# A change to a kernel

A Trainium2 kernel in raw Bass. Each change is traced through the code before it is run; then its result is given, and at the end why.

## The inputs

From the reference program:

~~~python
kernel_name = 'mk_adj_resnorm_d2_adj_r2_885b19'
~~~

The reference program's inputs, by name, type and shape:

~~~text
x: float32 [16, 512, 128]
adj: float32 [16, 512, 512]
L0_gnn_w_se: float32 [3, 128]
L0_gnn_b_se: float32 [3]
L0_gnn_conv1_w: float32 [128, 128, 1]
L0_gnn_bn1_g: float32 [128]
L0_gnn_bn1_b: float32 [128]
L0_gnn_bn1_m: float32 [128]
L0_gnn_bn1_v: float32 [128]
L0_gnn_conv2_w: float32 [128, 128, 17]
L0_gnn_bn2_g: float32 [128]
L0_gnn_bn2_b: float32 [128]
L0_gnn_bn2_m: float32 [128]
L0_gnn_bn2_v: float32 [128]
L0_gnn_w_msg: float32 [128, 128]
L0_gnn_b_msg: float32 [128]
L0_gnn_w_ih: float32 [384, 256]
L0_gnn_b_ih: float32 [384]
L0_gnn_w_hh: float32 [384, 128]
L0_gnn_b_hh: float32 [384]
L1_gnn_W1: float32 [5, 128, 256]
L1_gnn_b1: float32 [5, 256]
L1_gnn_W2: float32 [5, 256, 128]
L1_gnn_b2: float32 [5, 128]
L1_gnn_fusion_w: float32 [5]
~~~

## The kernel

This version passes the check below. Parts that the changes do not touch are left out, as marked.

~~~python
import numpy as np
import concourse.bass as bass
from concourse import mybir
from contextlib import ExitStack
B, N, D = 16, 512, 128
TAPS = 17
PAD = (TAPS - 1) // 2
EPS = 1e-5
GROUPS = [list(range(25)), [0, 1, 2, 3, 4, 5, 6, 7, 8], [0, 9, 10, 11, 12, 13, 14],
          [6, 7, 8, 12, 13, 14], [3, 4, 5, 9, 10, 11]]
HID = 256
GN = 25
SLOT = 32
PAIRS = B // 2
GSIZE = [2 * len(g) for g in GROUPS]
GOFF = [sum(GSIZE[:g]) for g in range(len(GROUPS))]
CC = sum(GSIZE)
NG = len(GROUPS)
CH = N // D
# ... lines 20 to 41 left out
C_SEL = 0
C_SELT = C_SEL + CC
C_SAME = C_SELT + 64
C_G5 = C_SAME + CC
C_G5T = C_G5 + NG
C_ID = C_G5T + CC
C_ROW = C_ID + D
C_ONE = C_ROW + 3
C_MH = C_ONE + 1
NCONST = C_MH + 8
# ... lines 52 to 63 left out
    for side, rows in enumerate(dist_rows()):
# ... lines 65 to 69 left out
def gnn_kernel(nc, xT, adjT, consts, vecs, w_rows, b_rows, w_c1, w_c2, w_ih, w_hh, w_msg, b_msg,
# ... lines 71 to 77 left out
    with ctx:
        def sb(name, shape, dt=fp32):
            return ctx.enter_context(nc.sbuf_tensor(name, shape, dt))
        def sem(name):
            return ctx.enter_context(nc.semaphore(name))
        def full(ap):
            return ap.bitcast(fp32)
        cst = sb("cst", [128, NCONST])
        vec = sb("vec", [128, NV])
        brow = sb("brow", [64, 1])
# ... lines 88 to 101 left out
        P_VE, P_RS, P_S1, P_S2, P_T1, P_T2, P_A1, P_A2, P_R, P_Z, P_RH, P_ZH = 0, 2, 4, 5, 6, 7, 8, 9, 10, 11, 12, 13
        xin = [sb(f"xin{p}", [128, N]) for p in range(2)]
        xkeep = [sb(f"xkeep{p}", [128, N]) for p in range(2)]
# ... lines 105 to 111 stand in the diff
        ph_h = [sb(f"ph_h{p}", [128, 3, PH], fp32r) for p in range(2)]
        ph_l = [sb(f"ph_l{p}", [128, 3, PH], fp32r) for p in range(2)]
        am = sb("am", [128, CH, N])
        am_h = sb("am_h", [128, CH, N], fp32r); am_l = sb("am_l", [128, CH, N], fp32r)
        mt = sb("mt", [128, N])
        m_h = [sb(f"m_h{p}", [128, N], fp32r) for p in range(2)]
        m_l = [sb(f"m_l{p}", [128, N], fp32r) for p in range(2)]
        n_h = sb("n_h", [128, N], fp32r); n_l = sb("n_l", [128, N], fp32r)
# ... lines 120 to 123 left out
        yn = sb("yn", [128, CH, D]); st = sb("st", [128, CH, 6]); mv = sb("mv", [128, CH, 2]); base = sb("base", [128, CH + 1]); rs = sb("rs", [128, CH + 1])
        yo = [sb(f"yo{p}", [128, CH, D]) for p in range(2)]
        x1 = sb("x1", [64, PAIRS, D])
        bd = sb("bd", [64, PAIRS, 64])
        ac = sb("ac", [CC, PAIRS, CC])
        dg = sb("dg", [CC, 4, PAIRS])
        dinv = sb("dinv", [CC, PAIRS])
        fw = sb("fw", [CC, NG]); fs = sb("fs", [CC, 4]); fe = sb("fe", [CC, NG]); wcol = sb("wcol", [CC, 1])
        b2g = sb("b2g", [NG, D]); b2r = sb("b2r", [CC, D])
        gw1 = sb("gw1", [128, NG, HID]); gw2 = sb("gw2", [128, NG, 2, D]); gb1 = sb("gb1", [128, NG, 2])
        ring = [ctx.enter_context(nc.psum_tensor(f"ring{i}", [128, N], fp32)) for i in range(2)]
        p_bc = ctx.enter_context(nc.psum_tensor("p_bc", [128, N], fp32))
        p_a = ctx.enter_context(nc.psum_tensor("p_a", [128, N], fp32))
        p_r, p_z, p_gi, p_gh = [ctx.enter_context(nc.psum_tensor(n, [128, N], fp32)) for n in ("p_r", "p_z", "p_gi", "p_gh")]
        s_cst = sem("s_cst"); s_small = sem("s_small"); s_w1d = sem("s_w1d"); s_w2d = sem("s_w2d"); s_wgd = sem("s_wgd")
        s_gd = sem("s_gd"); s_bdd = sem("s_bdd"); s_zero = sem("s_zero")
        s_prm = sem("s_prm"); s_pow = sem("s_pow"); s_wsum = sem("s_wsum")
        s_w1s = sem("s_w1s"); s_wohi = sem("s_wohi"); s_wolo = sem("s_wolo"); s_wgs = sem("s_wgs")
        s_bdi = sem("s_bdi"); s_sel1m = sem("s_sel1m"); s_sel1 = sem("s_sel1"); s_acm = sem("s_acm"); s_ac = sem("s_ac")
        s_deg = sem("s_deg"); s_dg = sem("s_dg"); s_dpow = sem("s_dpow"); s_dinv = sem("s_dinv")
        s_fw = sem("s_fw"); s_fe = sem("s_fe"); s_wcol = sem("s_wcol"); s_b2m = sem("s_b2m"); s_b2r = sem("s_b2r")
        s_x = [sem(f"s_x{p}") for p in range(2)]
        s_adj = [sem(f"s_adj{p}") for p in range(2)]
        s_xh = sem("s_xh"); s_xl = sem("s_xl"); s_xk = sem("s_xk")
        s_rows = sem("s_rows"); s_u = sem("s_u"); s_ab = sem("s_ab"); s_val = sem("s_val"); s_valh = sem("s_valh")
        s_left = sem("s_left"); s_right = sem("s_right")
        s_c1 = sem("s_c1"); s_h1 = sem("s_h1"); s_pho = sem("s_pho"); s_phd = sem("s_phd"); s_phh = sem("s_phh"); s_phl = sem("s_phl")
        s_msg = sem("s_msg"); s_mt = sem("s_mt"); s_mh = sem("s_mh"); s_ml = sem("s_ml")
        s_d = [sem(f"s_d{c}") for c in range(CH)]; s_e = [sem(f"s_e{c}") for c in range(CH)]
        s_am = [sem(f"s_am{c}") for c in range(CH)]; s_amh = sem("s_amh"); s_aml = sem("s_aml")
        s_bc = sem("s_bc"); s_a = sem("s_a"); s_ca = sem("s_ca"); s_cu = sem("s_cu"); s_cv = sem("s_cv"); s_ch = sem("s_ch"); s_cl = sem("s_cl")
        s_nmp = sem("s_nmp"); s_nh = sem("s_nh"); s_nl = sem("s_nl")
# ... lines 156 to 166 stand in the diff
        sel1 = part(wc2, 0, 64, CC)
        xs, ag = part(adj[0], 0, CC, D), part(adj[0], PAIRS * D, CC, D)
# ... lines 169 to 301 stand in the diff
                eng.wait_ge(semaphore, n)
        def batches(eng, step):
            step(0, 0, lambda k: k)
            step(1, 1, lambda k: 1 + k)
            with eng.Fori(1, PAIRS - 1) as i:
                for p in range(2):
                    known = {}
                    def count(k, p=p, known=known):
# ... lines 310 to 320 left out
        def static(b, value):
            return isinstance(b, int) and b == value
        S_ROWS, S_C1, S_MSG, S_T, S_NMP, S_D0 = 0, 1, 2, 3, 4, 5
        def bank(p, k):
            return ring[(9 * p + k) % 2]
        GATE = {"r": 0, "z": 1, "n": 2}
        @block.sync
        def _(sp):
# ... lines 329 to 338 left out
            sp.dma_start(wg[:, 0:2, :], w_ih[:, :, :]).then_inc(s_wgd, 16)
            sp.dma_start(wg[:, 2, :], w_hh[:, :]).then_inc(s_wgd, 16)
            sp.dma_start(xin[1][:], xT[1, :, :]).then_inc(s_x[1], 16)
            sp.wait_ge(s_zero, 4)
            for q in range(2):
                sp.dma_start(bd[SLOT * q:SLOT * q + GN, :, SLOT * q:SLOT * q + GN],
                             adjT[q::2, 0:GN, 0:GN].rearrange("j m n -> m j n")).then_inc(s_bdd, 16)
            sp.dma_start(fw[:], g_fw[:, :].to_broadcast([CC, NG])).then_inc(s_gd, 16)
            sp.dma_start(b2g[:], g_b2[:, :]).then_inc(s_gd, 16)
            sp.dma_start(gb1[:], g_b1[:, :, :]).then_inc(s_gd, 16)
            sp.dma_start(gw1[:], g_w1.rearrange("g p h -> p g h")).then_inc(s_gd, 16)
            sp.dma_start(gw2[:], g_w2.rearrange("g (h p) o -> p g h o", p=128)).then_inc(s_gd, 16)
            sp.dma_start(adj[1][:], adjT[1, :, :].rearrange("(c p) n -> p c n", p=128)).then_inc(s_adj[1], 16)
            def step(b, p, n):
                if not (static(b, B - 2) or static(b, B - 1)):
                    after(sp, s_xl, n(1)); after(sp, s_xh, n(1)); after(sp, s_xk, n(1)); after(sp, s_msg, n(1))
                    sp.dma_start(xin[p][:], xT[b + 2, :, :]).then_inc(s_x[p], 16)
                    after(sp, s_am[CH - 1], n(1))
                    sp.dma_start(adj[p][:], adjT[b + 2, :, :].rearrange("(c p) n -> p c n", p=128)).then_inc(s_adj[p], 16)
                if not static(b, 0):
                    store(b - 1, 1 - p, n(0))
            def store(b, p, count):
                after(sp, s_yo, count)
# ... lines 362 to 374 stand in the diff
                return nc.tensor.matmul(out_, w, x, start=start, stop=stop, skip_group_check=True)
            def mm3(out_, w_h, w_l, v_h, v_l, start=True, stop=True):
                mm(out_, w_h, v_h, start, False)
                mm(out_, w_h, v_l, False, False)
                return mm(out_, w_l, v_h, False, stop)
            def rows(p, n, k):
                after(pe, s_xh, n(k + 1)); after(pe, s_xl, n(k + 1))
                mm3(bank(1 - p, S_ROWS)[:], wrow_h[:], wrow_l[:], x_h[p][:], x_l[p][:]).then_inc(s_rows, 1)
            def conv1(p, n, k):
                mm3(bank(1 - p, S_C1)[:], wc1_h[:], wc1_l[:], x_h[p][:], x_l[p][:]).then_inc(s_c1, 1)
# ... lines 385 to 388 left out
            def dist(p, c):
                mm(bank(1 - p, S_D0 + c)[:], left[:, D * c:D * c + D], right[:]).then_inc(s_d[c], 1)
# ... lines 391 to 393 left out
            pe.wait_ge(s_u, 1); pe.wait_ge(s_w1d, 48)
# ... lines 395 to 409 left out
            def gate(out_, name, source, v_h, v_l, start, stop):
                cols = slice(D * GATE[name], D * GATE[name] + D)
# ... lines 412 to 416 left out
            def adjacency(stage):
# ... lines 418 to 430 left out
                else:
# ... lines 432 to 435 left out
                    mm(p_z[0:CC, 0:D], cst[0:NG, C_G5T:C_G5T + CC], b2g[:]).then_inc(s_b2m, 1)
            def step(b, p, n):
                q = 1 - p
                more = not static(b, B - 1)
                after(pe, s_phh, n(1)); after(pe, s_phl, n(1))
                after(pe, s_cu, n(0))
                if static(b, 0):
                    pe.wait_ge(s_wohi, 1); pe.wait_ge(s_wolo, 1)
# ... lines 444 to 449 stand in the diff
                if static(b, 0):
                    pe.wait_ge(s_wohi, 2); pe.wait_ge(s_wolo, 2)
# ... lines 452 to 457 stand in the diff
                    after(pe, s_u, n(2))
                    msg(q, n, 1)
                if not static(b, 0):
                    after(pe, s_y2, n(0))
                    if more:
# ... lines 463 to 466 left out
                after(pe, s_ca, n(0))
                if static(b, 0):
                    pe.wait_ge(s_wohi, 3); pe.wait_ge(s_wolo, 3)
# ... lines 470 to 475 stand in the diff
                else:
                    after(pe, s_e[2], n(1))
                for c in range(CH):
                    cols = slice(D * c, D * c + D)
                    last = mm3(bank(p, S_NMP)[:], m_h[p][:, cols], m_l[p][:, cols], am_h[:, c, :], am_l[:, c, :],
                               c == 0, c == CH - 1)
                last.then_inc(s_nmp, 1)
                if more:
                    after(pe, s_left, n(2)); after(pe, s_right, n(2))
                    if static(b, 0):
                        after(pe, s_h1, n(2))
                    after(pe, s_yn, n(0))
                    dist(q, 0)
# ... lines 489 to 494 stand in the diff
                after(pe, s_nh, n(1)); after(pe, s_nl, n(1))
                if more:
                    dist(q, 1)
                gate(p_r, "r", 1, n_h, n_l, False, False)
                if more:
                    after(pe, s_e[0], n(2))
                    dist(q, 2)
                gate(p_z, "z", 1, n_h, n_l, False, False)
                after(pe, s_tt, n(0)); gate(p_gi, "n", 1, n_h, n_l, True, False).then_inc(s_gn, 1)
                if more:
                    after(pe, s_e[1], n(2))
                    dist(q, 3)
                after(pe, s_ch, n(1)); after(pe, s_cl, n(1))
                gate(p_r, "r", 0, c_h, c_l, False, True).then_inc(s_gr, 1)
# ... lines 509 to 526 stand in the diff
                  scale=prm[:, P_S1:P_S1 + 1]).then_inc(s_h1, 1)
                after(act, s_h1, n(k + 1)); after(act, s_phl, n(k)); after(act, s_phh, n(k))
                A(ph[:, 0, :], h1[:, 1::2], ACT.Copy).then_inc(s_pho, 1)
            def keep_x(p, n, k):
                after(act, s_ya, n(k - 1)); after(act, s_cu, n(k - 1))
                A(xkeep[p][:], xin[p][:], ACT.Copy).then_inc(s_xk, 1)
            def msg_high(p, n, k):
                after(act, s_mt, n(k + 1)); after(act, s_nmp, n(k - 1))
                A(m_h[p][:], mt[:], ACT.Relu).then_inc(s_mh, 1)
            def exps(p, n, k, c):
                after(act, s_d[c], n(k + 1)); after(act, s_amh, n(k)); after(act, s_aml, n(k))
                A(am[:, c, :], bank(1 - p, S_D0 + c)[:], ACT.Exp).then_inc(s_e[c], 1)
            act.wait_ge(s_w2d, 16)
            A(wo_h[:], wc2[:, 1::2, :], ACT.Copy).then_inc(s_wohi, 1)
# ... lines 541 to 546 left out
            A(we_h[:], wc2[:, 0::2, :], ACT.Copy).then_inc(s_wohi, 1)
# ... lines 548 to 559 left out
            def candidate(n, k):
                after(act, s_tt, n(k + 1)); after(act, s_yb, n(k))
                A(nn[:], tt[:], ACT.Tanh, bias=vec[:, V_IN:V_IN + 1]).then_inc(s_nn, 1)
            def step(b, p, n):
                q = 1 - p
                more = not static(b, B - 1)
                if static(b, 0):
                    act.wait_ge(s_wolo, 2)
                    for h in range(2):
                        act.wait_ge(s_sel1m, h + 1)
                        A(sel1[:, pairs(h), :], banked((p_r, p_z)[h], 64, CC), ACT.Copy).then_inc(s_sel1, 1)
# ... lines 571 to 575 left out
                A(am_h[:], am[:], ACT.Copy).then_inc(s_amh, 1)
# ... lines 577 to 581 left out
                if not static(b, 0):
                    node_rows(p, n, -1)
                if more:
# ... lines 585 to 594 stand in the diff
                after(act, s_gr, n(1)); after(act, s_gg, n(0))
                A(rt[:], p_r[:], ACT.Tanh, bias=prm[:, P_RH:P_RH + 1], scale=0.5).then_inc(s_rt, 1)
# ... lines 597 to 605 stand in the diff
            nc.gpsimd.memset(bd[:], 0.0).then_inc(s_zero, 1)
            nc.gpsimd.memset(x1[:], 0.0).then_inc(s_zero, 1)
            nc.gpsimd.memset(h1[:, 0:PAD], 0.0).then_inc(s_zero, 1)
            nc.gpsimd.memset(h1[:, PAD + N:], 0.0).then_inc(s_zero, 1)
            pool.wait_ge(s_prm, 2)
            pool.wait_ge(s_cst, 16)
            TT(prm[:, P_RS:P_RS + 2], prm[:, P_VE:P_VE + 2], cst[:, C_MH:C_MH + 2], ALU.pow).then_inc(s_pow, 1)
# ... lines 613 to 619 stand in the diff
                after(pool, s_e[c], n(k + 1))
                TT(am[:, c, :], am[:, c, :], adj[p][:, c, :], ALU.mult).then_inc(s_am[c], 1)
            def powers(n, k):
                after(pool, s_base, n(k + 1))
                after(pool, s_yo, n(k))
                TT(rs[:], base[:], cst[:, C_MH:C_MH + CH + 1], ALU.pow).then_inc(s_rs, 1)
            rows_val(lambda k: k, 0)
            pool.wait_ge(s_w2d, 16)
            TT(wsum[:, 0:NO, :], wc2[:, 0:2 * NO:2, :], wc2[:, 1:2 * NO:2, :], ALU.add).then_inc(s_wsum, 1)
# ... lines 629 to 631 left out
            def step(b, p, n):
                q = 1 - p
                more = not static(b, B - 1)
                if more:
                    rows_val(n, 1)
                if not static(b, 0):
                    powers(n, -1)
                if static(b, 1):
                    pool.wait_ge(s_dg, 3)
                    TT(dg[:, 3, :], dg[:, 2, :], cst[0:CC, C_MH:C_MH + PAIRS], ALU.pow).then_inc(s_dpow, 1)
                if more:
                    for c in range(CH):
# ... lines 644 to 650 stand in the diff
            dve.wait_ge(s_small, 48)
            TS(prm[:, P_VE:P_VE + 1], vec[:, V_V1:V_V1 + 1], EPS, None, ALU.add).then_inc(s_prm, 1)
            TS(prm[:, P_VE + 1:P_VE + 2], vec[:, V_V2:V_V2 + 1], EPS, None, ALU.add).then_inc(s_prm, 1)
            def split_x(p, n, k):
# ... lines 655 to 657 left out
                TT(x_l[p][:], xin[p][:], full(x_h[p][:]), ALU.subtract).then_inc(s_xl, 1)
# ... lines 659 to 663 left out
            TT(wrow_l[:], wrow[:], full(wrow_h[:]), ALU.subtract).then_inc(s_w1s, 1)
            TT(wc1_l[:], wc1[:], full(wc1_h[:]), ALU.subtract).then_inc(s_w1s, 1)
# ... lines 666 to 668 left out
            TT(prm[:, P_R:P_R + 2], vec[:, V_IR:V_IR + 2], vec[:, V_HR:V_HR + 2], ALU.add).then_inc(s_prm, 1)
# ... lines 670 to 695 left out
            def msg_low(p, n, k):
                after(dve, s_mh, n(k + 1)); after(dve, s_mt, n(k + 1))
                STT(m_l[p][:], mt[:], 0.0, full(m_h[p][:]), ALU.max, ALU.subtract).then_inc(s_ml, 1)
# ... lines 699 to 734 left out
            def gate_mid(n, k):
# ... lines 736 to 738 left out
                STT(gg[:], p_gh[:], vec[:, V_HN:V_HN + 1], r1[:], ALU.add, ALU.mult).then_inc(s_gg, 1)
                after(dve, s_gg, n(k + 1)); after(dve, s_gi, n(k + 1)); after(dve, s_nn, n(k))
                TT(tt[:], p_gi[:], gg[:], ALU.add).then_inc(s_tt, 1)
            def result(p, n, k):
                after(dve, s_zt, n(k + 1)); after(dve, s_xk, n(k + 1)); after(dve, s_y2, n(k))
                STT(ya, zt[:], 3.0, xkeep[p][:], ALU.add, ALU.mult).then_inc(s_ya, 1)
                after(dve, s_nn, n(k + 1))
                STT(yb, zt[:], -1.0, nn[:], ALU.add, ALU.mult).then_inc(s_yb, 1)
                after(dve, s_ya, n(k + 1)); after(dve, s_yb, n(k + 1)); after(dve, s_t, n(k))
                TT(y2, ya, yb, ALU.subtract).then_inc(s_y2, 1)
            def stats(n, k):
# ... lines 750 to 752 left out
                last.then_inc(s_st, 1)
                after(dve, s_st, n(k + 1)); after(dve, s_base, n(k)); after(dve, s_yo, n(k))
            def moments(n, k):
                for c in range(CH):
                    last = nc.vector.bn_aggr(mv[:, c, :], st[:, c, :])
                last.then_inc(s_mv, 1)
                after(dve, s_mv, n(k + 1)); after(dve, s_rs, n(k))
# ... lines 760 to 774 stand in the diff
                if more:
                    split_x(q, n, 1)
                if not static(b, 0):
                    gate_mid(n, -1)
                    result(q, n, -1)
                after(dve, s_amh, n(1)); after(dve, s_nmp, n(0))
# ... lines 781 to 786 stand in the diff
                STT(cu[:].rearrange("p (k two) -> p two k", two=2), p_bc[:].rearrange("p (two k) -> p two k", two=2),
                    prm[:, P_S2:P_S2 + 1], xkeep[p][:].rearrange("p (k two) -> p two k", two=2),
                    ALU.mult, ALU.add).then_inc(s_cu, 1)
                if more:
                    msg_sum(q, n, 1)
                if not static(b, 0):
# ... lines 793 to 799 stand in the diff
                    adjacency(1)
                after(dve, s_ca, n(1)); after(dve, s_cu, n(1)); after(dve, s_ch, n(0)); after(dve, s_cl, n(0))
                TT(cv[:].rearrange("p (k two) -> p k two", two=2), cu[:].rearrange("p (k two) -> p k two", two=2),
# ... lines 803 to 810 stand in the diff
                if isinstance(b, int):
                    return (b - 1) // 2
# ... lines 813 to 816 left out
            with dve.Fori(1, PAIRS - 1) as i:
                loop_pair[0] = i
                for p in range(2):
                    known = {}
                    def count(k, p=p, known=known):
# ... lines 822 to 824 left out
                    step(count(0), p, count)
            step(B - 2, 0, lambda k: B - 2 + k)
# ... lines 827 to 837 stand in the diff
    import concourse.bacc as bacc
    from concourse.bass_utils import run_bass_kernel_spmd
# ... lines 840 to 847 left out
    for side, rows in enumerate(dist_rows()):
# ... lines 849 to 869 left out
~~~

## The check

Each version is built for the chip and then run in the instruction-level simulator with its race detector on. The run must end, and the outputs must be finite and agree with the reference within bounds. A version can fail by a data race, a semaphore race, a deadlock, NaN or inf, wrong values, a read of memory that it has not written, or a refusal by the build. The simulator fills memory that was never written with NaN and refuses most reads of bytes that still belong to an earlier tile.

## Change 1, to the kernel above

~~~diff
--- before.py
+++ after.py
@@ -105,7 +105,7 @@
         x_h = [sb(f"x_h{p}", [128, N], fp32r) for p in range(2)]
         x_l = [sb(f"x_l{p}", [128, N], fp32r) for p in range(2)]
         adj = [sb(f"adj{p}", [128, CH, N]) for p in range(2)]
-        u = sb("u", [64, N]); ab = sb("ab", [64, N]); val = sb("val", [64, N]); val_h = sb("val_h", [64, N], fp32r)
+        uab = sb("uab", [64, 2 * N]); u = uab[:, 0:N]; ab = uab[:, N:2 * N]; val = sb("val", [64, N]); val_h = sb("val_h", [64, N], fp32r)
         left = sb("left", [KD, N], fp32r); right = sb("right", [KD, N], fp32r)
         h1 = sb("h1", [128, N + 2 * PAD])
         ph = sb("ph", [128, 3, PH])
@@ -156,11 +156,14 @@
         s_gx = sem("s_gx"); s_gn = sem("s_gn"); s_gr = sem("s_gr"); s_gi = sem("s_gi"); s_gz = sem("s_gz")
         s_rt = sem("s_rt"); s_zt = sem("s_zt"); s_r1 = sem("s_r1"); s_gg = sem("s_gg"); s_tt = sem("s_tt"); s_nn = sem("s_nn")
         s_ya = sem("s_ya"); s_yb = sem("s_yb"); s_y2 = sem("s_y2")
-        s_t = sem("s_t"); s_yn = sem("s_yn"); s_st = sem("s_st"); s_mv = sem("s_mv"); s_base = sem("s_base"); s_rs = sem("s_rs"); s_yo = sem("s_yo")
+        s_t = sem("s_t"); s_yn = sem("s_yn"); s_st = sem("s_st"); s_mv = sem("s_mv"); s_base = sem("s_base"); s_rs = sem("s_rs"); s_grow = sem("s_grow"); s_yo = sem("s_yo")
         s_out = [sem(f"s_out{p}") for p in range(2)]
         s_q = [sem(f"s_q{i}") for i in range(18)]
         s_fin = sem("s_fin")
-        HP = PAIRS // 2
+        HP = 4
+        LOTS = [(0, 4), (4, PAIRS - 1), (PAIRS - 1, PAIRS)]
+        EARLY, LATE = (0, 1), (2,)
+        SPAN = {0: (0, PAIRS - 1), 1: (PAIRS - 1, PAIRS)}
         def part(t, a, rows, width):
             flat = t[:] if len(t.shape) == 2 else t[:].rearrange("p a b -> p (a b)")
             return flat[0:rows, a:a + PAIRS * width].rearrange("p (j w) -> p j w", w=width)
@@ -169,133 +172,176 @@
         agT, hT0 = part(adj[1], 0, 128, CC), part(adj[1], PAIRS * CC, 128, CC)
         hT1, sT = part(wc2, 0, 128, CC), part(wc2, PAIRS * CC, 128, CC)
         ss, o1 = part(am, 0, CC, D), part(am, PAIRS * D, CC, D)
-        o2, zz, yfin = xs, part(adj[0], PAIRS * D, 64, D), part(adj[1], 0, 64, D)
+        o2, zz = xs, part(adj[0], PAIRS * D, 64, D)
         hT = (hT0, hT1)
+        yfin = uab[:, 0:PAIRS * D].rearrange("p (j d) -> p j d", d=D)
         gst = sb("gst", [64, PAIRS, 6]); gmv = sb("gmv", [64, PAIRS, 2]); gbase = sb("gbase", [64, PAIRS]); grs = sb("grs", [64, PAIRS])
         (Q_SEL, Q_XS, Q_AGG, Q_AG, Q_TR, Q_AGT, Q_W1, Q_H0, Q_H1, Q_W2, Q_S, Q_TS, Q_SS, Q_AGG2, Q_O1, Q_O2, Q_SC, Q_FIN) = range(18)
-        W1_BANKS = (p_bc, p_a, p_r, p_z)
-        W2_BANKS = (p_gi, p_gh, ring[0], ring[1])
+        s_gmv = sem("s_gmv"); s_gbase = sem("s_gbase"); s_grs = sem("s_grs"); s_zz = sem("s_zz"); s_gst = sem("s_gst")
+        SEL_BANKS = (p_r, p_z, p_r)
+        AGG_BANKS = (p_gi, p_gh, p_z)
+        TR_BANKS = (p_r, p_z, p_gi)
+        W1_BANKS = (p_bc, p_a, ring[1], p_gh)
+        W2_BANKS = (p_r, p_z, p_gi)
+        W1_LATE = (ring[0], p_r)
+        W2_LATE = p_z
+        TS_BANKS = (p_bc, p_a, p_gi)
+        AGG2_BANKS = (ring[1], p_gh, p_gh)
+        SC_BANKS = (p_bc, p_a, ring[1])
+        def lot(i):
+            return slice(*LOTS[i])
+        def lot_size(i):
+            return LOTS[i][1] - LOTS[i][0]
         def pairs(h):
             return slice(HP * h, HP * h + HP)
         def group(g):
             return slice(GOFF[g], GOFF[g] + GSIZE[g])
-        def banked(bank_, rows, width):
-            return bank_[0:rows, 0:HP * width].rearrange("p (j w) -> p j w", w=width)
+        def banked(bank_, rows, width, count=HP):
+            return bank_[0:rows, 0:count * width].rearrange("p (j w) -> p j w", w=width)
         def cols(bank_, g):
-            return bank_[:, 0:PAIRS * GSIZE[g]].rearrange("p (j w) -> p j w", w=GSIZE[g])
-        def dinv_of(h):
-            return dinv[:, pairs(h)].unsqueeze(2).broadcast_to([CC, HP, D])
-        def groups_pe(pe, mm):
-            pe.wait_ge(s_yo, B)
-            pe.wait_ge(s_nl, B)
-            for h in range(2):
-                for j in range(HP):
-                    last = mm((p_bc, p_a)[h][0:CC, D * j:D * j + D], cst[0:64, C_SEL:C_SEL + CC], x1[:, HP * h + j, :])
+            return bank_[:, 0:(PAIRS - 1) * GSIZE[g]].rearrange("p (j w) -> p j w", w=GSIZE[g])
+        def dinv_of(i):
+            return dinv[:, lot(i)].unsqueeze(2).broadcast_to([CC, lot_size(i), D])
+        ERL = slice(0, PAIRS - 1)
+        class GroupsPE:
+            def select(self, pe, mm, i):
+                for n, j in enumerate(range(*LOTS[i])):
+                    last = mm(SEL_BANKS[i][0:CC, D * n:D * n + D], cst[0:64, C_SEL:C_SEL + CC], x1[:, j, :])
                 last.then_inc(s_q[Q_SEL], 1)
-            for h in range(2):
-                pe.wait_ge(s_q[Q_XS], h + 1)
-                for j in range(HP):
-                    last = mm((p_r, p_z)[h][0:CC, D * j:D * j + D], ac[:, HP * h + j, :], xs[:, HP * h + j, :])
+            def aggregate(self, pe, mm, i):
+                pe.wait_ge(s_q[Q_XS], i + 1)
+                for n, j in enumerate(range(*LOTS[i])):
+                    last = mm(AGG_BANKS[i][0:CC, D * n:D * n + D], ac[:, j, :], xs[:, j, :])
                 last.then_inc(s_q[Q_AGG], 1)
-            for h in range(2):
-                pe.wait_ge(s_q[Q_AG], h + 1)
-                for j in range(HP):
-                    last = nc.tensor.transpose((p_gi, p_gh)[h][:, CC * j:CC * j + CC], ag[:, HP * h + j, :],
-                                               cst[0:CC, C_ID:C_ID + CC])
+            def transpose(self, pe, mm, i):
+                pe.wait_ge(s_q[Q_AG], i + 1)
+                for n, j in enumerate(range(*LOTS[i])):
+                    last = nc.tensor.transpose(TR_BANKS[i][:, CC * n:CC * n + CC], ag[:, j, :], cst[0:CC, C_ID:C_ID + CC])
                 last.then_inc(s_q[Q_TR], 1)
-            pe.wait_ge(s_q[Q_AGT], 2)
-            for g in range(NG):
+            def first_early(self, pe, mm):
+                pe.wait_ge(s_q[Q_AGT], 2)
+                for g in range(NG):
+                    for k in range(2):
+                        if g >= 2:
+                            pe.wait_ge(s_q[(Q_H0, Q_H1)[k]], g - 1)
+                        mm(cols(W1_BANKS[(2 * g + k) % 4], g), gw1[:, g, D * k:D * k + D],
+                           agT[:, ERL, group(g)]).then_inc(s_q[Q_W1], 1)
+            def second_early(self, pe, mm):
+                for g in range(NG):
+                    pe.wait_ge(s_q[Q_H0], g + 1); pe.wait_ge(s_q[Q_H1], g + 1)
+                    if g >= 3:
+                        pe.wait_ge(s_q[Q_S], g - 2)
+                    for k in range(2):
+                        last = mm(cols(W2_BANKS[g % 3], g), gw2[:, g, k, :], hT[k][:, ERL, group(g)], k == 0, k == 1)
+                    last.then_inc(s_q[Q_W2], 1)
+            def first_late(self, pe, mm):
+                pe.wait_ge(s_q[Q_AGT], 3)
                 for k in range(2):
-                    if g >= 2:
-                        pe.wait_ge(s_q[(Q_H0, Q_H1)[k]], g - 1)
-                    mm(cols(W1_BANKS[(2 * g + k) % 4], g), gw1[:, g, D * k:D * k + D], agT[:, :, group(g)]).then_inc(s_q[Q_W1], 1)
-            for g in range(NG):
-                pe.wait_ge(s_q[Q_H0], g + 1); pe.wait_ge(s_q[Q_H1], g + 1)
-                if g >= 4:
-                    pe.wait_ge(s_q[Q_S], g - 3)
-                for k in range(2):
-                    last = mm(cols(W2_BANKS[g % 4], g), gw2[:, g, k, :], hT[k][:, :, group(g)], k == 0, k == 1)
+                    for g in range(NG):
+                        last = mm(W1_LATE[k][:, group(g)], gw1[:, g, D * k:D * k + D], agT[:, PAIRS - 1, group(g)])
+                    last.then_inc(s_q[Q_W1], 1)
+            def second_late(self, pe, mm):
+                pe.wait_ge(s_q[Q_H0], NG + 1); pe.wait_ge(s_q[Q_H1], NG + 1)
+                for g in range(NG):
+                    for k in range(2):
+                        last = mm(W2_LATE[:, group(g)], gw2[:, g, k, :], hT[k][:, PAIRS - 1, group(g)], k == 0, k == 1)
                 last.then_inc(s_q[Q_W2], 1)
-            pe.wait_ge(s_q[Q_S], NG)
-            for h in range(2):
-                for j in range(HP):
-                    last = nc.tensor.transpose((p_bc, p_a)[h][0:CC, D * j:D * j + D], sT[:, HP * h + j, :], cst[:, C_ID:C_ID + D])
+            def back(self, pe, mm, i):
+                pe.wait_ge(s_q[Q_S], NG + (i in LATE))
+                for n, j in enumerate(range(*LOTS[i])):
+                    last = nc.tensor.transpose(TS_BANKS[i][0:CC, D * n:D * n + D], sT[:, j, :], cst[:, C_ID:C_ID + D])
                 last.then_inc(s_q[Q_TS], 1)
-            for h in range(2):
-                pe.wait_ge(s_q[Q_SS], h + 1)
-                for j in range(HP):
-                    last = mm((p_r, p_z)[h][0:CC, D * j:D * j + D], ac[:, HP * h + j, :], ss[:, HP * h + j, :])
+            def aggregate2(self, pe, mm, i):
+                pe.wait_ge(s_q[Q_SS], i + 1)
+                if i in LATE:
+                    pe.wait_ge(s_q[Q_O1], 4)
+                for n, j in enumerate(range(*LOTS[i])):
+                    last = mm(AGG2_BANKS[i][0:CC, D * n:D * n + D], ac[:, j, :], ss[:, j, :])
                 last.then_inc(s_q[Q_AGG2], 1)
-            for h in range(2):
-                pe.wait_ge(s_q[Q_O2], h + 1)
-                for j in range(HP):
-                    last = mm((p_gi, p_gh)[h][0:64, D * j:D * j + D], cst[0:CC, C_SELT:C_SELT + 64], o2[:, HP * h + j, :])
+            def scatter(self, pe, mm, i):
+                pe.wait_ge(s_q[Q_O2], i + 1)
+                for n, j in enumerate(range(*LOTS[i])):
+                    last = mm(SC_BANKS[i][0:64, D * n:D * n + D], cst[0:CC, C_SELT:C_SELT + 64], o2[:, j, :])
                 last.then_inc(s_q[Q_SC], 1)
-        def groups_act(act):
-            A = nc.scalar.activation
-            for h in range(2):
-                act.wait_ge(s_q[Q_TR], h + 1)
-                A(agT[:, pairs(h), :], banked((p_gi, p_gh)[h], 128, CC), ACT.Copy).then_inc(s_q[Q_AGT], 1)
-            for g in range(NG):
+        class GroupsAct:
+            def channels(self, act, i):
+                act.wait_ge(s_q[Q_TR], i + 1)
+                nc.scalar.activation(agT[:, lot(i), :], banked(TR_BANKS[i], 128, CC, lot_size(i)), ACT.Copy).then_inc(s_q[Q_AGT], 1)
+            def hidden(self, act, g):
                 act.wait_ge(s_q[Q_W1], 2 * g + 1)
-                A(hT0[:, :, group(g)], cols(W1_BANKS[(2 * g) % 4], g), ACT.Relu, bias=gb1[:, g, 0:1]).then_inc(s_q[Q_H0], 1)
-            for g in range(NG):
+                nc.scalar.activation(hT0[:, ERL, group(g)], cols(W1_BANKS[(2 * g) % 4], g), ACT.Relu,
+                                     bias=gb1[:, g, 0:1]).then_inc(s_q[Q_H0], 1)
+            def hidden_late(self, act):
+                act.wait_ge(s_q[Q_W1], 2 * NG + 1)
+                for g in range(NG):
+                    last = nc.scalar.activation(hT0[:, PAIRS - 1, group(g)], W1_LATE[0][:, group(g)], ACT.Relu, bias=gb1[:, g, 0:1])
+                last.then_inc(s_q[Q_H0], 1)
+            def support(self, act, g):
                 act.wait_ge(s_q[Q_W2], g + 1)
-                A(sT[:, :, group(g)], cols(W2_BANKS[g % 4], g), ACT.Copy).then_inc(s_q[Q_S], 1)
-            act.wait_ge(s_wcol, 3)
-            for h in range(2):
-                act.wait_ge(s_q[Q_O1], 2 * h + 2)
-                A(o2[:, pairs(h), :], o1[:, pairs(h), :], ACT.Relu, scale=wcol[:, 0:1]).then_inc(s_q[Q_O2], 1)
-        def groups_pool(pool):
-            pool.wait_ge(s_gmv, 1)
-            nc.gpsimd.tensor_scalar(gbase[:], gmv[:, :, 1], 1.0, EPS, ALU.mult, ALU.add).then_inc(s_gbase, 1)
-            pool.wait_ge(s_gbase, 1)
-            nc.gpsimd.tensor_tensor(grs[:], gbase[:], cst[0:64, C_MH:C_MH + PAIRS], ALU.pow).then_inc(s_grs, 1)
-        def groups_dve(dve):
-            TT, TS = nc.vector.tensor_tensor, nc.vector.tensor_scalar
-            dve.wait_ge(s_fe, 1)
-            nc.vector.tensor_tensor_reduce(out=fw[:], in0=fe[:], in1=cst[0:CC, C_G5:C_G5 + NG], scale=1.0, scalar=0.0,
-                                           op0=ALU.mult, op1=ALU.add, accum_out=fs[:, 3:4]).then_inc(s_wcol, 1)
-            nc.vector.reciprocal(fs[:, 0:1], fs[:, 2:3]).then_inc(s_wcol, 1)
-            dve.wait_ge(s_wcol, 2)
-            TT(wcol[:], fs[:, 3:4], fs[:, 0:1], ALU.mult).then_inc(s_wcol, 1)
-            dve.wait_ge(s_dpow, 1)
-            TS(dg[:, 0, :], dg[:, 1, :], -1.0, 1.0, ALU.mult, ALU.add).then_inc(s_dinv, 1)
-            dve.wait_ge(s_dinv, 1)
-            TT(dinv[:], dg[:, 3, :], dg[:, 0, :], ALU.mult).then_inc(s_dinv, 1)
-            dve.wait_ge(s_dinv, 2)
-            for h in range(2):
-                dve.wait_ge(s_q[Q_SEL], h + 1)
-                TT(xs[:, pairs(h), :], banked((p_bc, p_a)[h], CC, D), dinv_of(h), ALU.mult).then_inc(s_q[Q_XS], 1)
-            for h in range(2):
-                dve.wait_ge(s_q[Q_AGG], h + 1)
-                TT(ag[:, pairs(h), :], banked((p_r, p_z)[h], CC, D), dinv_of(h), ALU.mult).then_inc(s_q[Q_AG], 1)
-            for g in range(NG):
+                nc.scalar.activation(sT[:, ERL, group(g)], cols(W2_BANKS[g % 3], g), ACT.Copy).then_inc(s_q[Q_S], 1)
+            def support_late(self, act):
+                act.wait_ge(s_q[Q_W2], NG + 1)
+                nc.scalar.activation(sT[:, PAIRS - 1, :], W2_LATE[:, 0:CC], ACT.Copy).then_inc(s_q[Q_S], 1)
+            def weigh(self, act, i):
+                act.wait_ge(s_wcol, 3)
+                act.wait_ge(s_q[Q_O1], 2 * i + 2)
+                nc.scalar.activation(o2[:, lot(i), :], o1[:, lot(i), :], ACT.Relu, scale=wcol[:, 0:1]).then_inc(s_q[Q_O2], 1)
+        def groups_power(pool, e):
+            js = slice(*SPAN[e])
+            pool.wait_ge(s_gmv, e + 1)
+            nc.gpsimd.tensor_scalar(gbase[:, js], gmv[:, js, 1], 1.0, EPS, ALU.mult, ALU.add).then_inc(s_gbase, 1)
+            pool.wait_ge(s_gbase, e + 1)
+            nc.gpsimd.tensor_tensor(grs[:, js], gbase[:, js], cst[0:64, C_MH:C_MH + js.stop - js.start], ALU.pow).then_inc(s_grs, 1)
+        class GroupsDVE:
+            def prepare(self, dve):
+                TT, TS = nc.vector.tensor_tensor, nc.vector.tensor_scalar
+                dve.wait_ge(s_fe, 1)
+                nc.vector.tensor_tensor_reduce(out=fw[:], in0=fe[:], in1=cst[0:CC, C_G5:C_G5 + NG], scale=1.0, scalar=0.0,
+                                               op0=ALU.mult, op1=ALU.add, accum_out=fs[:, 3:4]).then_inc(s_wcol, 1)
+                nc.vector.reciprocal(fs[:, 0:1], fs[:, 2:3]).then_inc(s_wcol, 1)
+                dve.wait_ge(s_wcol, 2)
+                TT(wcol[:], fs[:, 3:4], fs[:, 0:1], ALU.mult).then_inc(s_wcol, 1)
+                dve.wait_ge(s_dpow, 1)
+                TS(dg[:, 0, :], dg[:, 1, :], -1.0, 1.0, ALU.mult, ALU.add).then_inc(s_dinv, 1)
+                dve.wait_ge(s_dinv, 1)
+                TT(dinv[:], dg[:, 3, :], dg[:, 0, :], ALU.mult).then_inc(s_dinv, 1)
+                dve.wait_ge(s_dinv, 2)
+            def scaled(self, dve, i, done, banks, place, made):
+                dve.wait_ge(s_q[done], i + 1)
+                nc.vector.tensor_tensor(place[:, lot(i), :], banked(banks[i], CC, D, lot_size(i)), dinv_of(i), ALU.mult).then_inc(s_q[made], 1)
+            def hidden(self, dve, g):
                 dve.wait_ge(s_q[Q_W1], 2 * g + 2)
-                TS(hT1[:, :, group(g)], cols(W1_BANKS[(2 * g + 1) % 4], g), gb1[:, g, 1:2], 0.0, ALU.add, ALU.max).then_inc(s_q[Q_H1], 1)
-            for h in range(2):
-                dve.wait_ge(s_q[Q_TS], h + 1)
-                TT(ss[:, pairs(h), :], banked((p_bc, p_a)[h], CC, D), dinv_of(h), ALU.mult).then_inc(s_q[Q_SS], 1)
-            for h in range(2):
-                dve.wait_ge(s_q[Q_AGG2], h + 1)
-                TT(o1[:, pairs(h), :], banked((p_r, p_z)[h], CC, D), dinv_of(h), ALU.mult).then_inc(s_q[Q_O1], 1)
-                dve.wait_ge(s_q[Q_O1], 2 * h + 1)
-                TT(o1[:, pairs(h), :], o1[:, pairs(h), :], b2r[:].unsqueeze(1).broadcast_to([CC, HP, D]), ALU.add).then_inc(s_q[Q_O1], 1)
-            for h in range(2):
-                dve.wait_ge(s_q[Q_SC], h + 1)
-                TT(zz[:, pairs(h), :], banked((p_gi, p_gh)[h], 64, D), x1[:, pairs(h), :], ALU.add).then_inc(s_gz2, 1)
-                dve.wait_ge(s_gz2, h + 1)
-                for j in range(HP * h, HP * h + HP):
+                nc.vector.tensor_scalar(hT1[:, ERL, group(g)], cols(W1_BANKS[(2 * g + 1) % 4], g), gb1[:, g, 1:2], 0.0,
+                                        ALU.add, ALU.max).then_inc(s_q[Q_H1], 1)
+            def hidden_late(self, dve):
+                dve.wait_ge(s_q[Q_W1], 2 * NG + 2)
+                for g in range(NG):
+                    last = nc.vector.tensor_scalar(hT1[:, PAIRS - 1, group(g)], W1_LATE[1][:, group(g)], gb1[:, g, 1:2], 0.0,
+                                                   ALU.add, ALU.max)
+                last.then_inc(s_q[Q_H1], 1)
+            def biased(self, dve, i):
+                self.scaled(dve, i, Q_AGG2, AGG2_BANKS, o1, Q_O1)
+                dve.wait_ge(s_q[Q_O1], 2 * i + 1)
+                nc.vector.tensor_tensor(o1[:, lot(i), :], o1[:, lot(i), :], b2r[:].unsqueeze(1).broadcast_to([CC, lot_size(i), D]),
+                                        ALU.add).then_inc(s_q[Q_O1], 1)
+            def summed(self, dve, i):
+                dve.wait_ge(s_q[Q_SC], i + 1)
+                nc.vector.tensor_tensor(zz[:, lot(i), :], banked(SC_BANKS[i], 64, D, lot_size(i)), x1[:, lot(i), :], ALU.add).then_inc(s_zz, 1)
+                dve.wait_ge(s_zz, i + 1)
+                for j in range(*LOTS[i]):
                     last = nc.vector.bn_stats(gst[:, j, :], zz[:, j, :])
                 last.then_inc(s_gst, 1)
-            dve.wait_ge(s_gst, 2)
-            for j in range(PAIRS):
-                last = nc.vector.bn_aggr(gmv[:, j, :], gst[:, j, :])
-            last.then_inc(s_gmv, 1)
-            dve.wait_ge(s_gmv, 1); dve.wait_ge(s_grs, 1)
-            for j in range(PAIRS):
-                TS(yfin[:, j, :], zz[:, j, :], gmv[:, j, 0:1], grs[:, j:j + 1], ALU.subtract, ALU.mult).then_inc(s_q[Q_FIN], 1)
-        s_gmv = sem("s_gmv"); s_gbase = sem("s_gbase"); s_grs = sem("s_grs"); s_gz2 = sem("s_gz2"); s_gst = sem("s_gst")
+            def moments(self, dve, e):
+                dve.wait_ge(s_gst, (2, 3)[e])
+                for j in range(*SPAN[e]):
+                    last = nc.vector.bn_aggr(gmv[:, j, :], gst[:, j, :])
+                last.then_inc(s_gmv, 1)
+            def normalise(self, dve, e):
+                dve.wait_ge(s_gmv, e + 1); dve.wait_ge(s_grs, e + 1)
+                for j in range(*SPAN[e]):
+                    last = nc.vector.tensor_scalar(yfin[:, j, :], zz[:, j, :], gmv[:, j, 0:1], grs[:, j:j + 1], ALU.subtract, ALU.mult)
+                last.then_inc(s_q[Q_FIN], 1)
+        g_pe, g_act, g_dve = GroupsPE(), GroupsAct(), GroupsDVE()
         block = ctx.enter_context(nc.Block())
         def after(eng, semaphore, n):
             if not isinstance(n, int) or n > 0:
@@ -362,13 +408,15 @@
                 sp.dma_start(out[b, :, :].rearrange("(c p) d -> p c d", p=128), yo[p][:]).then_inc(s_out[p], 16)
             batches(sp, step)
             store(B - 1, 1, B)
-            for p in range(2):
-                sp.wait_ge(s_out[p], 16 * (B // 2))
-            sp.wait_ge(s_q[17], PAIRS)
-            for q in range(2):
-                sp.dma_start(out[q::2, 0:GN, :].rearrange("j n d -> n j d"),
-                             yfin[SLOT * q:SLOT * q + GN, :, :]).then_inc(s_fin, 16)
-            sp.wait_ge(s_fin, 32)
+            for e in range(2):
+                for p in range(2):
+                    sp.wait_ge(s_out[p], 16 * SPAN[e][1])
+                sp.wait_ge(s_q[Q_FIN], e + 1)
+                j0, j1 = SPAN[e]
+                for q in range(2):
+                    sp.dma_start(out[2 * j0 + q:2 * j1:2, 0:GN, :].rearrange("j n d -> n j d"),
+                                 yfin[SLOT * q:SLOT * q + GN, j0:j1, :]).then_inc(s_fin, 16)
+            sp.wait_ge(s_fin, 64)
         @block.tensor
         def _(pe):
             def mm(out_, w, x, start=True, stop=True):
@@ -444,6 +492,11 @@
                 conv_part(p_bc[:, HALF:N], wo_h, wo_l, 2, NO, p)
                 if static(b, 0):
                     adjacency(0)
+                if static(b, B - 1):
+                    pe.wait_ge(s_grow, B - 2)
+                    pe.wait_ge(s_rt, B - 1); pe.wait_ge(s_zt, B - 1)
+                    for i in EARLY:
+                        g_pe.select(pe, mm, i)
                 if more:
                     after(pe, s_e[2], n(1))
                     rows(q, n, 1)
@@ -452,6 +505,10 @@
                 conv_part(p_bc[:, 0:HALF], we_h, we_l, 1, NE, p).then_inc(s_bc, 1)
                 if static(b, 0):
                     adjacency(1)
+                if static(b, B - 1):
+                    pe.wait_ge(s_gg, B - 1); pe.wait_ge(s_tt, B - 1)
+                    for i in EARLY:
+                        g_pe.aggregate(pe, mm, i)
                 if more:
                     after(pe, s_e[3], n(1))
                     conv1(q, n, 1)
@@ -470,6 +527,9 @@
                 conv_part(p_a[:, 0:HALF], ws_h, ws_l, 0, NE, p).then_inc(s_a, 1)
                 if static(b, 0):
                     adjacency(2)
+                if static(b, B - 1):
+                    for i in EARLY:
+                        g_pe.transpose(pe, mm, i)
                 after(pe, s_amh, n(1)); after(pe, s_aml, n(1)); after(pe, s_mh, n(1)); after(pe, s_ml, n(1))
                 if more:
                     after(pe, s_mt, n(2))
@@ -489,6 +549,8 @@
                 if static(b, 0):
                     pe.wait_ge(s_wgs, 2)
                     pe.wait_ge(s_dg, 1); pe.wait_ge(s_b2r, 1)
+                if static(b, B - 1):
+                    pe.wait_ge(s_q[Q_AGT], 2)
                 after(pe, s_rt, n(0)); gate(p_r, "r", 2, x_h[p], x_l[p], True, False)
                 after(pe, s_zt, n(0)); gate(p_z, "z", 2, x_h[p], x_l[p], True, False)
                 after(pe, s_gg, n(0)); gate(p_gh, "n", 2, x_h[p], x_l[p], True, True).then_inc(s_gx, 1)
@@ -509,18 +571,36 @@
                 gate(p_gi, "n", 0, c_h, c_l, False, True).then_inc(s_gi, 1)
                 gate(p_z, "z", 0, c_h, c_l, False, True).then_inc(s_gz, 1)
             batches(pe, step)
+            pe.wait_ge(s_cu, B); pe.wait_ge(s_ca, B); pe.wait_ge(s_nl, B); pe.wait_ge(s_gg, B)
+            g_pe.first_early(pe, mm)
+            pe.wait_ge(s_rt, B); pe.wait_ge(s_zt, B); pe.wait_ge(s_tt, B)
+            g_pe.second_early(pe, mm)
             pe.wait_ge(s_y2, B)
             pe.wait_ge(s_yn, B - 1)
             transposes(1, 0)
-            groups_pe(pe, mm)
+            for i in EARLY:
+                g_pe.back(pe, mm, i)
+            for i in EARLY:
+                g_pe.aggregate2(pe, mm, i)
+            for i in EARLY:
+                g_pe.scatter(pe, mm, i)
+            pe.wait_ge(s_grow, B)
+            g_pe.select(pe, mm, 2)
+            g_pe.aggregate(pe, mm, 2)
+            g_pe.transpose(pe, mm, 2)
+            g_pe.first_late(pe, mm)
+            g_pe.second_late(pe, mm)
+            g_pe.back(pe, mm, 2)
+            g_pe.aggregate2(pe, mm, 2)
+            g_pe.scatter(pe, mm, 2)
         @block.scalar
         def _(act):
             A = nc.scalar.activation
             def rows_u(p, n, k):
                 after(act, s_rows, n(k + 1)); after(act, s_val, n(k))
-                A(u[:], bank(1 - p, S_ROWS)[0:64, :], ACT.Identity, bias=brow[:, 0:1]).then_inc(s_u, 1)
+                A(u, bank(1 - p, S_ROWS)[0:64, :], ACT.Identity, bias=brow[:, 0:1]).then_inc(s_u, 1)
                 after(act, s_u, n(k + 1))
-                A(ab[:], u[:], ACT.Identity, bias=cst[0:64, C_ROW + 1:C_ROW + 2], scale=cst[0:64, C_ROW:C_ROW + 1]).then_inc(s_ab, 1)
+                A(ab, u, ACT.Identity, bias=cst[0:64, C_ROW + 1:C_ROW + 2], scale=cst[0:64, C_ROW:C_ROW + 1]).then_inc(s_ab, 1)
             def first_conv(p, n, k):
                 after(act, s_c1, n(k + 1)); after(act, s_phd, n(k)); after(act, s_pho, n(k))
                 A(h1[:, PAD:PAD + N], bank(1 - p, S_C1)[:], ACT.Relu, bias=prm[:, P_A1:P_A1 + 1],
@@ -585,10 +665,13 @@
                     msg_high(q, n, 1)
                 after(act, s_a, n(1)); after(act, s_cv, n(0))
                 A(ca[:], p_a[:, 0:HALF], ACT.Identity, bias=prm[:, P_A2:P_A2 + 1], scale=prm[:, P_S2:P_S2 + 1]).then_inc(s_ca, 1)
+                if static(b, B - 1):
+                    for i in EARLY:
+                        g_act.channels(act, i)
+                after(act, s_nmp, n(1)); after(act, s_gn, n(0))
+                A(n_h[:], bank(p, S_NMP)[:], ACT.Copy).then_inc(s_nh, 1)
                 after(act, s_cv, n(1)); after(act, s_gz, n(0))
                 A(c_h[:], cv[:], ACT.Relu).then_inc(s_ch, 1)
-                after(act, s_nmp, n(1)); after(act, s_gn, n(0))
-                A(n_h[:], bank(p, S_NMP)[:], ACT.Copy).then_inc(s_nh, 1)
                 if more:
                     for c in range(CH):
                         exps(q, n, 1, c)
@@ -597,9 +680,19 @@
                 after(act, s_gz, n(1)); after(act, s_yb, n(0)); after(act, s_ya, n(0))
                 A(zt[:], p_z[:], ACT.Tanh, bias=prm[:, P_ZH:P_ZH + 1], scale=0.5).then_inc(s_zt, 1)
             batches(act, step)
-            candidate(lambda k: B + k, -1)
+            for g in range(NG):
+                g_act.hidden(act, g)
+                if g == 1:
+                    candidate(lambda k: B + k, -1)
+            for g in range(NG):
+                g_act.support(act, g)
             node_rows(1, lambda k: B + k, -1)
-            groups_act(act)
+            for i in EARLY:
+                g_act.weigh(act, i)
+            g_act.channels(act, 2)
+            g_act.hidden_late(act)
+            g_act.support_late(act)
+            g_act.weigh(act, 2)
         @block.gpsimd
         def _(pool):
             TT, TS = nc.gpsimd.tensor_tensor, nc.gpsimd.tensor_scalar
@@ -613,7 +706,7 @@
             def rows_val(n, k):
                 after(pool, s_u, n(k + 1)); after(pool, s_ab, n(k + 1)); after(pool, s_valh, n(k))
                 after(pool, s_left, n(k)); after(pool, s_right, n(k))
-                TT(val[:], u[:], ab[:], ALU.mult).then_inc(s_val, 1)
+                TT(val[:], u, ab, ALU.mult).then_inc(s_val, 1)
             def mask(p, n, k, c):
                 if c == 0:
                     after(pool, s_adj[p], dma_count(n, p, k))
@@ -644,7 +737,8 @@
                         mask(q, n, 1, c)
             batches(pool, step)
             powers(lambda k: B + k, -1)
-            groups_pool(pool)
+            for e in range(2):
+                groups_power(pool, e)
         @block.vector
         def _(dve):
             TT, TS, STT, CP = nc.vector.tensor_tensor, nc.vector.tensor_scalar, nc.vector.scalar_tensor_tensor, nc.vector.tensor_copy
@@ -760,15 +854,16 @@
                 TS(base[:, 0:CH], mv[:, :, 1], 1.0 + EPS, 4 * EPS * EPS, ALU.mult, ALU.add)
                 TS(base[:, CH:CH + 1], mv[:, 0, 1:2], 1.0, 4 * EPS, ALU.mult, ALU.add).then_inc(s_base, 1)
             def normalise(q, n, k, pair):
-                after(dve, s_rs, n(k + 1)); after(dve, s_mv, n(k + 1))
+                after(dve, s_mv, n(k + 1)); after(dve, s_rs, n(k + 1))
+                TS(x1[SLOT * q:SLOT * q + GN, pair, :], yn[0:GN, 0, :], mv[0:GN, 0, 0:1], rs[0:GN, CH:CH + 1],
+                   ALU.subtract, ALU.mult).then_inc(s_grow, 1)
                 if isinstance(n(k), int):
                     after(dve, s_out[q], 16 * (n(k) // 2))
                 else:
                     dve.wait_ge(s_out[q], (n(k) - q) * 8)
                 for c in range(CH):
-                    TS(yo[q][:, c, :], yn[:, c, :], mv[:, c, 0:1], rs[:, c:c + 1], ALU.subtract, ALU.mult)
-                TS(x1[SLOT * q:SLOT * q + GN, pair, :], yn[0:GN, 0, :], mv[0:GN, 0, 0:1], rs[0:GN, CH:CH + 1],
-                   ALU.subtract, ALU.mult).then_inc(s_yo, 1)
+                    last = TS(yo[q][:, c, :], yn[:, c, :], mv[:, c, 0:1], rs[:, c:c + 1], ALU.subtract, ALU.mult)
+                last.then_inc(s_yo, 1)
             def step(b, p, n):
                 q = 1 - p
                 more = not static(b, B - 1)
@@ -781,6 +876,10 @@
                 TT(am_l[:], am[:], full(am_h[:]), ALU.subtract).then_inc(s_aml, 1)
                 if more:
                     left_right(n, 1)
+                if static(b, B - 1):
+                    g_dve.prepare(dve)
+                    for i in EARLY:
+                        g_dve.scaled(dve, i, Q_SEL, SEL_BANKS, xs, Q_XS)
                 if static(b, 0):
                     adjacency(0)
                 after(dve, s_bc, n(1)); after(dve, s_cv, n(0)); after(dve, s_xk, n(1))
@@ -793,7 +892,11 @@
                     stats(n, -1)
                 if more:
                     phases(q, n, 1)
-                    msg_low(q, n, 1)
+                if static(b, B - 1):
+                    for i in EARLY:
+                        g_dve.scaled(dve, i, Q_AGG, AGG_BANKS, ag, Q_AG)
+                after(dve, s_nh, n(1)); after(dve, s_gn, n(0))
+                TT(n_l[:], bank(p, S_NMP)[:], full(n_h[:]), ALU.subtract).then_inc(s_nl, 1)
                 if not static(b, 0):
                     moments(n, -1)
                 if static(b, 0):
@@ -803,8 +906,8 @@
                    ca[:].unsqueeze(2).broadcast_to([128, HALF, 2]), ALU.add).then_inc(s_cv, 1)
                 after(dve, s_ch, n(1)); after(dve, s_cv, n(1)); after(dve, s_gz, n(0))
                 STT(c_l[:], cv[:], 0.0, full(c_h[:]), ALU.max, ALU.subtract).then_inc(s_cl, 1)
-                after(dve, s_nh, n(1)); after(dve, s_gn, n(0))
-                TT(n_l[:], bank(p, S_NMP)[:], full(n_h[:]), ALU.subtract).then_inc(s_nl, 1)
+                if more:
+                    msg_low(q, n, 1)
                 if not static(b, 0):
                     normalise(q, n, -1, pair_of(b, p, n))
             def pair_of(b, p, n):
@@ -827,11 +930,28 @@
             step(B - 1, 1, lambda k: B - 1 + k)
             last = lambda k: B + k
             gate_mid(last, -1)
+            for g in range(NG):
+                g_dve.hidden(dve, g)
             result(1, last, -1)
             stats(last, -1)
             moments(last, -1)
+            for i in EARLY:
+                g_dve.scaled(dve, i, Q_TS, TS_BANKS, ss, Q_SS)
             normalise(1, last, -1, PAIRS - 1)
-            groups_dve(dve)
+            for i in EARLY:
+                g_dve.biased(dve, i)
+            g_dve.scaled(dve, 2, Q_SEL, SEL_BANKS, xs, Q_XS)
+            g_dve.scaled(dve, 2, Q_AGG, AGG_BANKS, ag, Q_AG)
+            for i in EARLY:
+                g_dve.summed(dve, i)
+            g_dve.hidden_late(dve)
+            g_dve.moments(dve, 0)
+            g_dve.scaled(dve, 2, Q_TS, TS_BANKS, ss, Q_SS)
+            g_dve.biased(dve, 2)
+            g_dve.normalise(dve, 0)
+            g_dve.summed(dve, 2)
+            g_dve.moments(dve, 1)
+            g_dve.normalise(dve, 1)
 def kernel(x, adj, L0_gnn_w_se, L0_gnn_b_se, L0_gnn_conv1_w, L0_gnn_bn1_g, L0_gnn_bn1_b, L0_gnn_bn1_m, L0_gnn_bn1_v,
            L0_gnn_conv2_w, L0_gnn_bn2_g, L0_gnn_bn2_b, L0_gnn_bn2_m, L0_gnn_bn2_v, L0_gnn_w_msg, L0_gnn_b_msg,
            L0_gnn_w_ih, L0_gnn_b_ih, L0_gnn_w_hh, L0_gnn_b_hh, L1_gnn_W1, L1_gnn_b1, L1_gnn_W2, L1_gnn_b2, L1_gnn_fusion_w):
~~~

### Trace

1. Hunks in order.
   - `u`, `ab` become halves of `uab` [64, 1024].
   - `s_grow` is added. `HP = 4`, three `LOTS`, `SPAN`.
   - `yfin` moves to `uab`. `s_gz2` becomes `s_zz`. Bank tables and lot methods replace `groups_*`.
   - SP's final stores split by `SPAN`.
   - PE step 15 gains select, aggregate and transpose; the PE tail is rewritten.
   - ACT gains `channels` at step 15, `n_h` moves before `c_h`, and the tail is rewritten. Pool runs `groups_power` twice.
   - DVE: `normalise` writes `x1` first, `n_l` moves before `moments` and `adjacency(1)`, `msg_low` moves after `c_l`, and the tail is rewritten.

2. Shapes. GSIZE = 50, 18, 14, 12, 12, so CC = 106. Lots hold 4, 3 and 1 pairs. Widest uses: 4*128 = 512 columns, 4*106 = 424, and 7*50 = 350. The late tables use 106. All fit one 512-column bank. `uab` has the bytes of `u` plus `ab`. `yfin` needs 8*128 = 1024 columns, exactly `uab`.

3. Does `x1` hold pairs 0..6 when PE selects at b = 15? `pe.wait_ge(s_grow, B - 2)` is 14, and `normalise` increments once per sample, so samples 0..13 are written. Sample 14 writes pair 7, which is disjoint. The late select waits for 16. Closed.

4. Banks in step 15. Select writes `p_r`, `p_z` after `s_rt`, `s_zt` >= 15, the reads of sample 14. Aggregate writes `p_gi`, `p_gh` after `s_gg`, `s_tt` >= 15. Transposes return to `p_r`, `p_z` after `Q_XS` reached 2 (waited in aggregate) and `Q_AG`. The gates then wait `s_q[Q_AGT]` >= 2, and `Q_AG` = 2 has freed `p_gi` and `p_gh`. The first gate matmul in each bank has start True, so old bits do not matter, as the Trainium skill's PSUM page states for the first matmul of a group.

5. Can step 15 lock up? PE: odd conv, select, even conv (`s_bc`), aggregate, transposes of sample 14, `s_a`, group transposes, NMP. DVE: `gate_mid`, `result`, `am_l`, select scaling, `cu`, `stats`, aggregate scaling, `n_l`. ACT: `node_rows`, `ca`, `channels`, `n_h`. `stats` needs `node_rows`, which comes before ACT's `Q_TR` wait, and its PE transpose precedes PE's `Q_AG` wait. `n_l` needs `n_h`, which needs NMP, all after the scaled copies. No cycle.

6. Does moving `n_h` and `n_l` create one in an ordinary step, say b = 6? NMP waits `amh`, `aml`, `mh`, `ml` at 7. `s_ml` = 7 was made in step 5, still before this step. It also waits `s_mt` at 8, and `msg_sum` stands before `n_l`. `cv` and `c_h` now follow, and PE asks for `s_ch` only after the `n_h` gates. `dist(q, 2)` needs `s_e[0]`, after `c_h` on ACT, and `c_h` needs `cv`, which needs nothing PE issues after `dist(q, 1)`. Closed. `m_l[q]` is overwritten later than before, still behind `after(dve, s_nmp, n(0))`.

7. Step 0: DVE's `adjacency(1)` now stands behind `n_l`, and NMP stands behind PE's `adjacency(2)`. If stage 2 on PE needs a result of DVE stage 1, this is a cycle. The bodies of both functions are left out. The printed `pe.wait_ge(s_dg, 1); pe.wait_ge(s_b2r, 1)` stand after NMP, compatible with stage 1 making only those two. Which stage makes `s_ac` is not printed. No cycle is shown, but a risk remains.

8. First layer, early. PE waits `s_cu`, `s_ca`, `s_nl`, `s_gg` at 16, covering `p_bc`, `p_a`, `ring[1]` (NMP is `bank(1, 4)` = ring[13 % 2]) and `p_gh`. At g = 2 it waits H0, H1 >= 1, at g = 4 >= 3: the bank was last used by g - 2. ACT runs hidden 0, 1, then `candidate`, which needs `s_tt` = 16; DVE issues `tt` before its hidden work. No cycle.

9. Second layer, early: `p_r`, `p_z`, `p_gi` after `s_rt`, `s_zt`, `s_tt` at 16. g = 3 waits S >= 1, g = 4 waits S >= 2. Closed. The final node transposes' bank is unprinted. `ring[0]` is free by `s_yn` 15; `ring[1]` has H0 = 5 behind it, and `Q_SS`, after `stats` on DVE, guards its next write.

10. Back waits S >= 5; `p_bc`, `p_a` were cleared by H0/H1 = 5. Aggregate2 writes `ring[1]`, `p_gh` after SS. O1 counts 1, 2, 3, 4 and `weigh` waits 2 and 4. Scatter reuses `p_bc`, `p_a` after O2, and both SS counts passed. Closed.

11. Late lot. Select uses `p_r` (S >= 5). Aggregate uses `p_z`. Transpose uses `p_gi`. W1 counts 11, 12 go to `ring[0]` and to `p_r` (XS = 3 passed). W2 uses `p_z` after AG = 3; each g finishes its two matmuls before the next start, so clearing the bank's bits harms no open sum. Back uses `p_gi` after AGT = 3. Aggregate2 uses `p_gh` after O1 >= 4. Scatter uses `ring[1]`. DVE's early `summed` needs only PE's early scatter, issued before select 2.

12. Aliases. `zz` shares `ag`: lot i of `ag` is transposed before `zz` lot i is written. `o2` over `xs` is likewise per lot. `xs` in `adj[0]` needs sample 14's mask finished; it ran on Pool in step 13, behind the `s_amh` DVE has met. `agT` in `adj[1]` needs sample 15's mask from step 14, behind `am_h`, which consumes it. `ss`, `o1` over `am` follow `aml` = 16. `yfin` over `u`, `ab` follows `s_val` = 16 through `left_right`. All have readers finished.

13. Stores. Can `s_out[p]` >= 112 be met by pieces of a later DMA? The Trainium skill's DMA page warns that two DMAs in flight on one semaphore can do that. Here `normalise` for sample 14 waits `s_out[0]` = 16*7 before filling `yo[0]`, so store 14 is issued only after store 12 landed; sample 15 is alike. Slices 0:14:2 and 1:14:2 give 7 samples each, 14:16:2 and 15:16:2 one each. Four stores give `s_fin` = 64. Q_FIN counts 1, 2 by `last`.

14. Pool: `groups_power` waits `s_gmv` 1, 2, with 7 or 1 columns of the 8 at C_MH. `moments(0)` waits gst 2, `moments(1)` waits 3. `s_yo` now fires on the last `yo` write, and `x1` has its own `s_grow`.

15. Forecast. No printed line yields a race, unwritten read or cycle. The riskiest new access is the step-15 reuse of `p_r`/`p_z`, closed by `s_rt`/`s_zt` at B - 1 and `Q_AGT` at 2. The main doubt is the unprinted adjacency stages of step 7, which would give a deadlock. A pass is expected.

Verdict before the run: it passes the check (chance of passing: 77 in 100).

### Result

The version passed the check.

## Why change 1 passed

A near version failed with a data race:

~~~text
RaceCondition: Single-core race (core 0)
READ(x1) without proper synchronization with prior op WRITE(x1) which is DVE instruction #569, but this READ is only synchronized with DVE instructions through #567.
Prior Instruction I-2447 : DVE TensorScalarPtr wait:S[s_rs]>=14 out=[dt.float32@x1_set+33536:[[1024, 25], [1, 128]]] in=[dt.float32@yn_set:[[512, 25], [1, 128]], dt.float32@mv_set:[[8, 25], [1, 1]], dt.float32@rs_set+4:[[5, 25], [1, 1]]] op0=AluOpType.subtract reverse0=False op1=AluOpType.mult reverse1=False apply_transpose=False is_tensor_scalar_addr=False is_scalar_tensor_tensor=False is_tensor_tensor_scan=False negate_second_output=False  update:S[s_grow]++1
[cut]
~~~

From that version to this one:

~~~diff
--- before.py
+++ after.py
@@ -494,4 +494,5 @@
                     adjacency(0)
                 if static(b, B - 1):
+                    pe.wait_ge(s_grow, B - 2)
                     pe.wait_ge(s_rt, B - 1); pe.wait_ge(s_zt, B - 1)
                     for i in EARLY:
~~~

The place most likely to break is the early selection in PE's step for `b = 15`. It reads `x1[:, j, :]` for pairs 0..6, that is samples 0..13, while DVE is still running. `pe.wait_ge(s_grow, B - 2)` waits for 14, and `normalise` adds one per sample directly on the `x1` write, so sample 13's write is complete. Sample 14 writes pair 7, outside the early lots.

The near version lacks only that wait. Its message names a DVE write with `wait:S[s_rs]>=14` and `update:S[s_grow]++1` at offset 33536. This is 32*1024 + 768: partition 32, pair 6, hence sample 13. The read was ordered only through DVE #567, two before #569. In step 14 the order is `c_l`, `msg_low`, the `x1` write, so #567 is likely `c_l`, which PE had met through `s_cl`. The `s_rt`, `s_zt` waits protect banks and do not cover this `x1` write.

In the earlier kernel `pe.wait_ge(s_yo, B)` gave the protection, since `s_yo` fired on the `x1` write. The deciding rule comes from the code and the message: a cross-engine read needs a wait whose count covers the producing write.

The trace in hindsight. The forecast was right. Step 3 decided it: it asked whether pairs 0..6 are written, and closed that with `s_grow` at 14, the very line the near version lacks. Step 15 ranked the `p_r`/`p_z` reuse as riskiest, whereas the demonstrated risk is the `x1` read. Step 7 rested on left-out adjacency bodies, step 5 partly on those of `stats` and `node_rows`, step 12 on that of `left_right`, and step 9 on an unprinted transpose bank. The pass settles the step 7 deadlock doubt and shows no race in the simulator at the other places; a chip run is not run. Step 12 did not list the reuse of `wc2` by `hT1` and `sT`.

To carry over. When a tail phase is moved into the last loop step, recount for each buffer it reads which producer write the consumer's waits cover. Waits that free its PSUM banks do not order its SBUF inputs unless what they cover includes the producing write.
